# A change to a kernel

A Trainium2 kernel in raw Bass. Each change is traced through the code before it is run; then its result is given, and at the end why.

## The inputs

From the reference program:

~~~python
kernel_name = 'mk_xattn_ffn_d2_seqx_r8_b5cb1b'
~~~

The reference program's inputs, by name, type and shape:

~~~text
x: float32 [4, 512, 128]
ctx_1024: float32 [4, 77, 128]
mask_Bx1xSxS2_ik1: int32 [4, 1, 512, 77]
L0_xattn_W_q: float32 [128, 128]
L0_xattn_b_q: float32 [128]
L0_xattn_W_k: float32 [128, 128]
L0_xattn_b_k: float32 [128]
L0_xattn_W_v: float32 [128, 128]
L0_xattn_b_v: float32 [128]
L0_xattn_W_o: float32 [128, 128]
L0_xattn_b_o: float32 [128]
L0_ffn_ln1_g: float32 [128]
L0_ffn_ln1_b: float32 [128]
L0_ffn_ln2_g: float32 [128]
L0_ffn_ln2_b: float32 [128]
L0_ffn_wq: float32 [128, 128]
L0_ffn_bq: float32 [128]
L0_ffn_wk: float32 [128, 128]
L0_ffn_bk: float32 [128]
L0_ffn_wv: float32 [128, 128]
L0_ffn_bv: float32 [128]
L0_ffn_wo: float32 [128, 128]
L0_ffn_bo: float32 [128]
L0_ffn_gate_w: float32 [128, 8]
L0_ffn_gate_b: float32 [8]
L0_ffn_w1: float32 [8, 128, 512]
L0_ffn_b1: float32 [8, 512]
L0_ffn_w2: float32 [8, 512, 128]
L0_ffn_b2: float32 [8, 128]
L1_xattn_Wq: float32 [128, 128]
L1_xattn_bq: float32 [128]
L1_xattn_Wkv: float32 [128, 256]
L1_xattn_bkv: float32 [256]
L1_xattn_Wo: float32 [128, 128]
L1_xattn_bo: float32 [128]
L1_ffn_w_router: float32 [128]
L1_ffn_W1: float32 [128, 512]
L1_ffn_b1: float32 [512]
L1_ffn_W2: float32 [512, 128]
L1_ffn_b2: float32 [128]
~~~

## The kernel

This version passes the check below. Parts that the changes do not touch are left out, as marked.

~~~python
from contextlib import ExitStack
import concourse.bass as bass
from concourse import mybir
F32 = mybir.dt.float32
BF16 = mybir.dt.bfloat16
I32 = mybir.dt.int32
ALU = mybir.AluOpType
ACT = mybir.ActivationFunctionType
AX = mybir.AxisListType
B, S, D, SC = 4, 512, 128, 77
H = 16
DK = D // H
P = 128
NT = S // P
G, HG = 4, 4
NE, F = 8, 512
NF = F // P
TOPK = S // 2
EPS = 1e-5
PROD = 9 * DK
ALIBI = 6
CORNER = S - (S - SC) - 1
BIG = 2.0 ** 60
QSCALE = DK ** -0.5
MAXROW = P - 3
SCP = 96
W_NAMES = ["q0", "k0", "v0", "o0", "q1", "k1", "v1", "o1", "q2", "k2", "v2", "o2"]
C_NAMES = ["bq0", "bk0", "bq1", "bk1", "bq2", "bk2", "g1", "c1", "g2", "c2"]
R_NAMES = ["bv0", "bo0", "bv1", "bo1", "bv2", "bo2", "fb2", "router"]
RING = 3
NPROBS = [8, 4]
LEAD = 8
KINDS = {
# ... lines 34 to 57 left out
    "strips": (None, [("act", 0.5)], ["pv"]),
    "stats": (None, [("dve", 1.9), ("pool", 1.0)], ["attn", "acc", "load", "norm"]),
    "norm": (None, [("dve", 0.9)], ["stats"]),
    "residual": (None, [("pool", 1.0)], []),
    "base": (None, [("dve", 0.6)], []),
    "down": (None, [("pe", 0.9)], ["up", "fup"]),
# ... lines 64 to 68 left out
USES_RING = {k for k, kind in KINDS.items() if kind[0]}
class Step:
    def __init__(self, st, kind, a=0, x=0):
        self.st, self.kind, self.a, self.x = st, kind, a, x
        self.n, self.bank, self.freed = 0, None, None
def attention_steps(st, a):
# ... lines 75 to 78 left out
    def add(kind, x=0):
        steps.append(Step(st, kind, a, x))
    def take(n):
        nonlocal emitted
        for _ in range(n):
            if emitted < groups * per:
                add("max", emitted)
            emitted += 1
            if a == 1:
                if emitted % per == 0 and emitted <= groups * per:
                    add("parts", emitted // per - 1)
                if emitted % per == 3 and per < emitted < (groups + 1) * per:
                    add("rows", emitted // per - 1)
    if a == 1:
# ... lines 93 to 98 left out
    for e in range(total + 12):
        if e < total:
            add("exp", e)
            if a == 1:
                take(1)
        if e >= 5 and (e - 5) % HG == 0 and (e - 5) // HG < total // HG:
            k = (e - 5) // HG
            add("pv", k)
            if (k + 1) % (exps // HG) == 0:
                add("strips", (k + 1) // (exps // HG) - 1)
        if e >= exps + 4 and (e - exps - 4) % exps == 3 and (e - exps - 4) // exps < groups:
            add("heads", (e - exps - 4) // exps)
    have = {s.x for s in steps if s.kind == "heads"}
# ... lines 112 to 117 left out
def stream_steps(st):
    steps = []
    def add(kind, a=0, x=0):
        steps.append(Step(st, kind, a, x))
# ... lines 122 to 146 left out
    else:
# ... lines 148 to 160 left out
        tiles = [(e, f) for e in range(NE) for f in range(NF)]
        for n, (e, f) in enumerate(tiles):
            if n + 2 < len(tiles):
                add("up", 0, tiles[n + 2])
# ... lines 165 to 192 left out
    ring = [s for s in steps if s.kind in USES_RING]
    for u, s in enumerate(ring):
        s.bank = u % RING
        if u >= RING:
            before = ring[u - RING]
            s.freed = (KINDS[before.kind][0], before.n + 1)
        else:
            before = [b for v, b in enumerate(ring) if v % RING == s.bank][-1]
            s.freed = (KINDS[before.kind][0], 0)
    return steps, seen
STEPS, TOTAL = zip(*[stream_steps(st) for st in range(2)])
def merged():
# ... lines 205 to 209 left out
    def start(q):
        ready = [done[q.st].get(k, 0.0) for k in KINDS[q.kind][2]]
        if q.kind == "exp" and q.a == 1:
            ready = [starts.get(("rows", q.x // (HG * NT)), 0.0)]
        if q.bank is not None:
            ready.append(bank_free[q.st].get(q.bank, 0.0))
        engine = KINDS[q.kind][1][0][0]
        return max([free.get(engine, 0.0)] + ready)
    while any(at[st] < len(STEPS[st]) for st in range(2)):
        ways = [(start(STEPS[st][at[st]]), at[st] / len(STEPS[st]), st) for st in range(2) if at[st] < len(STEPS[st])]
        when, _, st = min(ways)
# ... lines 221 to 228 left out
        done[st][q.kind] = when
        if q.kind == "rows" and q.a == 1:
            starts["rows", q.x] = when
        if q.bank is not None:
            bank_free[st][q.bank] = when
    return order
def find(st, kind, a=None, x=None):
    return next(s for s in STEPS[st] if s.kind == kind and a in (None, s.a) and x in (None, s.x))
def build(nc, t):
    ctx = ExitStack()
    def sb(name, shape, dt=F32):
        return ctx.enter_context(nc.sbuf_tensor(name, shape, dt))
    def bank(name):
        return ctx.enter_context(nc.psum_tensor(name, [P, 512], F32))
    def sem(name):
        return ctx.enter_context(nc.semaphore(name))
    with ctx:
        w_sb = sb("w_sb", [P, len(W_NAMES), D])
        W = {n: w_sb[:, k, :] for k, n in enumerate(W_NAMES)}
        c_sb = sb("c_sb", [P, len(C_NAMES)])
        C = {n: c_sb[:, k:k + 1] for k, n in enumerate(C_NAMES)}
        qbias = sb("qbias", [P, 3])
        r_sb = sb("r_sb", [P, len(R_NAMES), D])
        R = {n: r_sb[:, k, :] for k, n in enumerate(R_NAMES)}
# ... lines 253 to 263 left out
        eye4 = sb("eye4", [SC, HG, SC], BF16)
        lower = sb("lower", [P, P])
        falling = sb("falling", [P, NE])
        halfneg = sb("halfneg", [P, NT])
        slopes = sb("slopes", [SC, 3, H, SC], BF16)
        corner = sb("corner", [SC, P], BF16)
        x0 = sb("x0", [P, NT, D])
        x1 = sb("x1", [P, NT, D])
        u1 = sb("u1", [P, NT, D])
        y = sb("y", [P, NT, D])
        x2 = sb("x2", [P, NT, D])
        x3 = sb("x3", [P, NT, D])
        mask_in = sb("mask_in", [P, NT, SC], I32)
        mask_neg = sb("mask_neg", [P, NT, SC], BF16)
        maskT = sb("maskT", [SCP, S], BF16)
        logit = sb("logit", [P, NT, NE])
        top = sb("top", [P, NT])
        hot = sb("hot", [P, NT, NE])
        pick = sb("pick", [P, NT, NE])
        hotT = sb("hotT", [NE, S])
        score = sb("score", [P, NT])
        junk = sb("junk", [P, S])
        counts = sb("counts", [P, NT, 3])
        rank = sb("rank", [P, NT])
        esig = sb("esig", [P, NT])
        weight = sb("weight", [P, NT])
        kp = sb("kp", [P, 3, S], BF16)
        qst01 = sb("qst01", [P, H, S], BF16)
        qst = [qst01, qst01, sb("qst2", [P, H, S], BF16)]
        kst = [sb("kst0", [P, H, SCP], BF16), sb("kst1", [P, H, S], BF16), sb("kst2", [P, H, SCP], BF16)]
        vx = [sb("vx0", [SCP, 1, H, 32]), sb("vx1", [P, NT, H, 32]), sb("vx2", [SCP, 1, H, 32])]
        class Stream:
            def __init__(self, st):
                def own(name, shape, dt=F32):
                    return sb(f"{name}_{st}", shape, dt)
                self.z = own("z", [P, NT, D])
                self.zT = own("zT", [P, S])
                self.res = own("res", [P, NT, D])
                self.stats = own("stats", [P, NT, 6])
                self.meanvar = own("meanvar", [P, NT, 2])
                self.vareps = own("vareps", [P, NT])
                self.rstd = own("rstd", [P, NT])
                self.lin = own("lin", [P, S])
                self.rest = own("rest", [P, S])
                self.qp = own("qp", [P, 3, S], BF16)
                self.ctx_in = own("ctx_in", [SC, D])
                self.ctxT = own("ctxT", [P, SC])
                self.kc = own("kc", [P, SC])
                self.kcr = own("kcr", [P, SC])
                self.kcp = own("kcp", [P, 3, SC], BF16)
                self.negmax = own("negmax", [P, NT, H])
                self.negrest = own("negrest", [P, NT, H])
                self.negp = own("negp", [P, NT, 3, H], BF16)
                self.mT = own("mT", [3 * H, S], BF16)
                self.probs = own("probs", [P, NPROBS[st], S])
                self.strips = self.lin
                self.rden = own("rden", [P, NT, HG])
                self.ring = [bank(f"ring{st}_{k}") for k in range(RING)]
                self.acc = bank(f"acc{st}")
        streams = [Stream(0), Stream(1)]
        mid = streams[1].probs
        counted = {
            "sync": "x_loaded ctx_loaded mask_loaded kctx_filled q_filled k_filled rows_filled stored",
            "tensor": "for_act for_dve max_scores scores for_mid pv_done down_done",
            "scalar": "act_took probs mid strips_ready sig_ready",
            "vector": "dve_took max_taken mask_num var_ready z_ready split_done kctx_parts kctx_lin max_parts "
                      "base_ready acc_done score_ready weight_ready summed out_ready",
            "gpsimd": "rstd_ready res_ready",
        }
        batch_counts = [{
            "x_loaded": 16 * (1 - st), "ctx_loaded": 16, "mask_loaded": 16 * (1 - st), "kctx_filled": 16 * 9,
            "stored": 16 * st, "q_filled": 16 * 9 * (2 - st), "k_filled": 16 * 9 * (1 - st),
            "rows_filled": 16 * sum(q.kind == "rows" for q in STEPS[st]),
            "for_act": TOTAL[st]["act_took"], "for_dve": TOTAL[st]["dve_took"], "max_scores": TOTAL[st]["max_taken"],
            "scores": TOTAL[st]["probs"], "for_mid": TOTAL[st].get("mid", 0), "pv_done": TOTAL[st]["pv"],
            "down_done": TOTAL[st].get("down", 0), "strips_ready": G * (2 - st), "sig_ready": st,
            "mask_num": 1 - st, "var_ready": 3, "z_ready": 3, "split_done": TOTAL[st]["split"], "kctx_parts": 1,
            "kctx_lin": 1, "max_parts": TOTAL[st]["parts"], "base_ready": st, "acc_done": NE * st,
            "score_ready": st, "weight_ready": st, "summed": st, "out_ready": st,
            "rstd_ready": 3, "res_ready": TOTAL[st]["residual"],
            "act_took": TOTAL[st]["act_took"], "dve_took": TOTAL[st]["dve_took"], "max_taken": TOTAL[st]["max_taken"],
            "probs": TOTAL[st]["probs"], "mid": TOTAL[st].get("mid", 0),
        } for st in range(2)]
        signals = [{n: sem(f"{n}_{st}") for names in counted.values() for n in names.split()} for st in range(2)]
        sig0, sig1 = signals
        per_batch = {signals[st][n]: count for st in range(2) for n, count in batch_counts[st].items()}
        consts, consts2, ones, cleared, cleared1, padded, pool_chain, qbias_ready, dma_order = (
            sem(n) for n in ("consts", "consts2", "ones", "cleared", "cleared1", "padded", "pool_chain",
                             "qbias_ready", "dma_order"))
        chains = [sem(f"dve_chain{k}") for k in range(3)]
        def start_at_one(eng, name):
            for st in range(2):
                for n in counted[name].split():
                    eng.sem_inc(signals[st][n], 1)
        def counter(eng):
            def at(semaphore, b, count):
                per = per_batch[semaphore]
                if isinstance(b, int):
                    return per * b + (1 + count)
                value = eng.alloc_register()
                eng.reg_add(value, eng.to_reg(per * b), 1 + count)
                return value
            return at
        def run(eng, body):
            for q in STEPS[0]:
                body(0, q, 0)
            with eng.Fori(0, B - 1) as j:
                for q in merged():
                    body(j + 1 if q.st == 0 else j, q, 1)
            for q in STEPS[1]:
                body(B - 1, q, 2)
        N_CONST, N_CONST2 = 7, 16
        block = ctx.enter_context(nc.Block())
        @block.sync
        def _(sp):
            start_at_one(sp, "sync")
            def constants():
                for dst, name in [(ident, "ident"), (halfneg, "halfneg"), (c_sb, "c"), (w_sb, "w"),
                                  (identb, "identb"), (eye4, "eye4")]:
                    sp.dma_start(dst[:], t[name]).then_inc(consts, 16)
                sp.dma_start(r_sb[:], t["r"].partition_broadcast(P)).then_inc(consts, 16)
                sp.wait_ge(cleared, 3)
                sp.wait_ge(cleared1, 3)
                sp.dma_start(kst[0][MAXROW:P, :, 0:SC], t["kones"][:, :, 0:SC]).then_inc(ones, 16)
                sp.dma_start(kst[1][MAXROW:P], t["kones"]).then_inc(ones, 16)
                sp.dma_start(kst[2][PROD:PROD + ALIBI, :, 0:SC], t["kalibi"]).then_inc(consts2, 16)
                sp.dma_start(kst[2][MAXROW:P, :, 0:SC], t["kones"][:, :, 0:SC]).then_inc(consts2, 16)
                sp.dma_start(qst[2][PROD:PROD + ALIBI], t["qalibi"]).then_inc(consts2, 16)
                sp.dma_start(gate_b[:], t["gate_b"].partition_broadcast(P)).then_inc(consts2, 16)
                for dst, name in [(slopes, "slopes"), (corner, "corner"), (fb1, "fb1"), (b1, "b1"), (b2, "b2"),
                                  (gate_w, "gate_w"), (lower, "lower"), (falling, "falling"), (w1, "w1"), (w2, "w2"),
                                  (fw1, "fw1"), (fw2, "fw2")]:
                    sp.dma_start(dst[:], t[name]).then_inc(consts2, 16)
            def spread(dst, parts, width, filled, is_query):
                for i3 in range(3):
                    for j3 in range(3):
                        row = (i3 * 3 + j3) * DK
                        to = dst[row:row + DK, :, 0:width]
                        sp.dma_start(to.rearrange("d h t -> d (h t)") if width == S else to,
                                     parts[:, i3 if is_query else j3, :]).then_inc(filled, 16)
            at = counter(sp)
            def body(b, q, section):
                st, v, sig = q.st, streams[q.st], signals[q.st]
                if q.kind == "load":
                    took = at(sig["for_act"], b, 0)
                    if st == 0:
                        masked, added = at(sig["mask_num"], b, 0), at(sig["res_ready"], b, 0)
                        sp.wait_ge(sig["mask_num"], masked)
                        sp.wait_ge(sig["res_ready"], added)
                    sp.wait_ge(sig["for_act"], took)
                    sp.sem_inc(dma_order, 1)
                    if st == 0:
                        sp.dma_start(x0[:], t["x"][bass.ds(b, 1)].rearrange("o (t p) d -> p (o t) d", p=P))\
                            .then_inc(sig0["x_loaded"], 16)
                    sp.dma_start(v.ctx_in[:], t["ctx"][bass.ds(b, 1)].rearrange("o k d -> (o k) d"))\
                        .then_inc(sig["ctx_loaded"], 16)
                    if st == 0:
                        sp.dma_start(mask_in[:], t["mask"][bass.ds(b, 1)].rearrange("o e (t p) k -> p (o e t) k", p=P))\
                            .then_inc(sig0["mask_loaded"], 16)
                    if section == 0:
                        constants()
                elif q.kind == "ctxsplit":
                    sp.wait_ge(sig["kctx_parts"], at(sig["kctx_parts"], b, 1))
                    spread(kst[2 * st], v.kcp, SC, sig["kctx_filled"], False)
                elif q.kind == "split":
                    sp.wait_ge(sig["split_done"], at(sig["split_done"], b, q.n + 1))
                    if q.x == 0:
                        spread(qst[q.a], v.qp, S, sig["q_filled"], True)
                    else:
                        spread(kst[1], kp, S, sig["k_filled"], False)
                elif q.kind == "rows":
                    nh, h0 = (HG, q.x * HG) if q.a == 1 else (H, 0)
                    sp.wait_ge(sig["act_took"], at(sig["act_took"], b, q.n + 1))
                    sp.dma_start(qst[q.a][MAXROW:P, h0:h0 + nh].rearrange("p h t -> p (h t)"),
                                 v.mT[0:3 * nh, :]).then_inc(sig["rows_filled"], 16)
                elif q.kind == "out":
                    sp.wait_ge(sig1["out_ready"], at(sig1["out_ready"], b, 1))
                    sp.sem_inc(dma_order, 1)
                    sp.dma_start(t["out"][bass.ds(b, 1)].rearrange("o (t p) d -> p (o t) d", p=P), x3[:])\
                        .then_inc(sig1["stored"], 16)
            run(sp, body)
            sp.wait_ge(sig1["stored"], 1 + 16 * B)
        @block.gpsimd
        def _(pool):
            start_at_one(pool, "gpsimd")
            for a in range(3):
                nc.gpsimd.memset(vx[a][:], 0.0).then_inc(pool_chain, 1)
            pool.wait_ge(pool_chain, 3)
            for a in range(3):
                nc.gpsimd.memset(vx[a][0:(P if a == 1 else SC), :, :, DK:DK + 1], 1.0).then_inc(padded, 1)
            pool.wait_ge(padded, 3)
            for k, clear in enumerate((kst[1][P // 2:P], kst[2][:], qst[2][P // 2:P])):
                if k:
                    pool.wait_ge(cleared1, k)
                nc.gpsimd.memset(clear.bitcast(I32), 0).then_inc(cleared1, 1)
            pool.wait_ge(cleared1, 3)
            pool.wait_ge(consts, 16 * N_CONST)
            at = counter(pool)
            def body(b, q, _):
                st, v, sig = q.st, streams[q.st], signals[q.st]
                if q.kind == "stats":
                    pool.wait_ge(sig["var_ready"], at(sig["var_ready"], b, q.n + 1))
                    nc.gpsimd.tensor_tensor(v.rstd[:], v.vareps[:], halfneg[:], ALU.pow)\
                        .then_inc(sig["rstd_ready"], 1)
                elif q.kind == "residual":
                    if q.a == 0:
                        pool.wait_ge(sig0["x_loaded"], at(sig0["x_loaded"], b, 16))
                        pool.wait_ge(sig0["dve_took"], at(sig0["dve_took"], b, 0))
                    elif q.a == 1:
                        pool.wait_ge(sig0["z_ready"], at(sig0["z_ready"], b, 2))
                        pool.wait_ge(sig0["dve_took"], at(sig0["dve_took"], b, find(0, "attn", 0).n + 1))
                    else:
                        pool.wait_ge(sig1["acc_done"], at(sig1["acc_done"], b, NE))
                        pool.wait_ge(sig1["dve_took"], at(sig1["dve_took"], b, 0))
                    x = [x0, u1, x2][q.a]
                    nc.gpsimd.tensor_tensor(v.res[:], x[:], R[f"bo{q.a}"].unsqueeze(1).to_broadcast([P, NT, D]),
                                            ALU.add)\
                        .then_inc(sig["res_ready"], 1)
            run(pool, body)
        @block.scalar
        def _(act):
            start_at_one(act, "scalar")
            act.wait_ge(consts, 16 * N_CONST)
            act.wait_ge(cleared, 3)
            act.wait_ge(qbias_ready, 1)
            at = counter(act)
            def body(b, q, _):
                st, v, sig = q.st, streams[q.st], signals[q.st]
                if KINDS[q.kind][0] == "act_took":
                    src = v.ring[q.bank]
                    src_b = src[:, 0:256].bitcast(BF16)
                    act.wait_ge(sig["for_act"], at(sig["for_act"], b, q.n + 1))
                    if q.kind == "ctx":
                        ins = nc.scalar.activation(v.ctxT[:], src[:, 0:SC], ACT.Copy)
                    elif q.kind == "mask":
                        ins = nc.scalar.activation(maskT[0:SC], src_b[0:SC, :], ACT.Copy)
                    elif q.kind == "z" and (st, q.a) in ((0, 1), (1, 0)):
                        g, c = ("g1", "c1") if st == 0 else ("g2", "c2")
                        ins = nc.scalar.activation(v.zT[:], src[:], ACT.Identity, bias=C[c], scale=C[g])
                    elif q.kind in ("z", "o"):
                        ins = nc.scalar.activation(v.zT[:], src[:], ACT.Copy)
                    elif q.kind in ("q", "k"):
                        act.wait_ge(sig["split_done"], at(sig["split_done"], b, find(st, "split", q.a, q.kind == "k").n))
                        if q.kind == "q":
                            ins = nc.scalar.activation(v.lin[:], src[:], ACT.Identity, bias=qbias[:, q.a:q.a + 1],
                                                       scale=QSCALE)
                        else:
                            ins = nc.scalar.activation(v.lin[:], src[:], ACT.Identity, bias=C["bk1"])
                    elif q.kind == "rows":
                        nh = HG if q.a == 1 else H
                        rows = find(st, "parts", q.a, q.x).n
                        act.wait_ge(sig["rows_filled"], at(sig["rows_filled"], b, 16 * rows))
                        ins = nc.scalar.activation(v.mT[0:3 * nh, :], src_b[0:3 * nh, :], ACT.Copy)
                    elif q.kind == "hot":
                        ins = nc.scalar.activation(hotT[:], src[0:NE, :], ACT.Copy)
                    ins.then_inc(sig["act_took"], 1)
                elif q.kind == "exp":
                    rows = P if q.a == 1 else SCP
                    act.wait_ge(sig["scores"], at(sig["scores"], b, q.n + 1))
                    act.wait_ge(sig["pv_done"], at(sig["pv_done"], b, max(q.n - NPROBS[st] + HG, 0) // HG))
                    nc.scalar.activation(v.probs[0:rows, q.n % NPROBS[st]], v.ring[q.bank][0:rows, :], ACT.Exp)\
                        .then_inc(sig["probs"], 1)
                elif q.kind == "strips":
                    groups = G * (q.a if st == 0 else 0) + q.x
                    last = find(st, "pv", q.a, (q.x + 1) * (NT if q.a == 1 else 1) - 1)
                    act.wait_ge(sig["pv_done"], at(sig["pv_done"], b, last.n + 1))
                    before = [s for s in STEPS[st] if s.kind == "heads"]
                    act.wait_ge(sig["for_dve"], at(sig["for_dve"], b, before[groups - 1].n + 1 if groups else 0))
                    nc.scalar.activation(v.strips[:], v.acc[:], ACT.Copy).then_inc(sig["strips_ready"], 1)
                elif q.kind == "up":
                    act.wait_ge(sig["for_mid"], at(sig["for_mid"], b, q.n + 1))
                    act.wait_ge(sig1["down_done"], at(sig1["down_done"], b, max(q.n - NF + 1, 0)))
                    e, f = q.x
                    nc.scalar.activation(mid[:, f], v.ring[q.bank][:], ACT.Relu, bias=b1[:, e, f:f + 1])\
                        .then_inc(sig["mid"], 1)
                elif q.kind == "fup":
                    act.wait_ge(sig["for_mid"], at(sig["for_mid"], b, q.n + 1))
                    nc.scalar.activation(mid[:, q.x], v.ring[q.bank][:], ACT.Gelu_apprx_tanh, bias=fb1[:, q.x:q.x + 1])\
                        .then_inc(sig["mid"], 1)
                elif q.kind == "score":
                    act.wait_ge(sig1["score_ready"], at(sig1["score_ready"], b, 1))
                    nc.scalar.activation(esig[:], score[:], ACT.Exp, scale=-1.0).then_inc(sig1["sig_ready"], 1)
            run(act, body)
        @block.tensor
        def _(pe):
            start_at_one(pe, "tensor")
            pe.wait_ge(consts, 16 * N_CONST)
            pe.wait_ge(padded, 3)
            pe.wait_ge(cleared, 3)
            waited = [False]
            def transposes(dst, src, eye):
                for k in range(NT):
                    ins = nc.tensor.transpose(dst[:, k * P:(k + 1) * P], src(k), eye)
                return ins
            at = counter(pe)
            def body(b, q, section):
                st, v, sig = q.st, streams[q.st], signals[q.st]
                if st == 1 and not waited[0]:
                    waited[0] = True
                    pe.wait_ge(consts2, 16 * N_CONST2)
                a, x = q.a, q.x
                if q.kind in USES_RING:
                    pe.wait_ge(signals[st][q.freed[0]], at(signals[st][q.freed[0]], b, q.freed[1]))
                    dst = v.ring[q.bank]
                    dst_b = dst[:, 0:256].bitcast(BF16)
                if q.kind == "ctx":
                    pe.wait_ge(sig["ctx_loaded"], at(sig["ctx_loaded"], b, 16))
                    nc.tensor.transpose(dst[:, 0:SC], v.ctx_in[:], ident[0:SC, 0:SC]).then_inc(sig["for_act"], 1)
                elif q.kind == "ctxkv":
                    pe.wait_ge(sig["act_took"], at(sig["act_took"], b, find(st, "ctx").n + 1))
                    nc.tensor.matmul(dst[:, 0:SC], W[f"k{2 * st}"], v.ctxT[:], start=True, stop=True)
                    nc.tensor.matmul(dst[0:SC, D:2 * D], v.ctxT[:], W[f"v{2 * st}"], start=True, stop=True)\
                        .then_inc(sig["for_dve"], 1)
                elif q.kind == "mask":
                    pe.wait_ge(sig0["mask_num"], at(sig0["mask_num"], b, 1))
                    transposes(dst_b[0:SC], lambda k: mask_neg[:, k, :], identb[:]).then_inc(sig["for_act"], 1)
                elif q.kind == "z":
                    norm = [[0, 2], [0, None, 1, 2]][st][a]
                    pe.wait_ge(sig["z_ready"], at(sig["z_ready"], b, norm + 1))
                    transposes(dst, lambda k: v.z[:, k, :], ident[:]).then_inc(sig["for_act"], 1)
                elif q.kind in ("q", "k"):
                    pe.wait_ge(sig["act_took"], at(sig["act_took"], b, find(st, "z", a).n + 1))
                    nc.tensor.matmul(dst[:], W[f"{q.kind}{a}"], v.zT[:], start=True, stop=True)\
                        .then_inc(sig["for_act"], 1)
                elif q.kind == "v":
                    for k in range(NT):
                        ins = nc.tensor.matmul(dst[:, k * P:(k + 1) * P], v.zT[:, k * P:(k + 1) * P], W["v1"],
                                               start=True, stop=True, skip_group_check=True)
                    ins.then_inc(sig["for_dve"], 1)
                elif q.kind == "max":
                    if section == 0 and x == 0:
                        pe.wait_ge(ones, 16 * 2)
                    if x == 0:
                        pe.wait_ge(sig["q_filled"], at(sig["q_filled"], b, 16 * 9 * (1 + (a == 1))))
                        filled = sig["k_filled"] if a == 1 else sig["kctx_filled"]
                        pe.wait_ge(filled, at(filled, b, 16 * 9))
                    if a == 1:
                        h, k = divmod(x, NT)
                        ins = nc.tensor.matmul(dst[:], qst[1][0:MAXROW, h, k * P:(k + 1) * P], kst[1][0:MAXROW, h, :],
                                               start=True, stop=True)
                    else:
                        g, k = divmod(x, NT)
                        first = True
                        if a == 0:
                            if x == 0:
                                pe.wait_ge(sig0["act_took"], at(sig0["act_took"], b, find(0, "mask").n + 1))
                            nc.tensor.matmul(dst[:, 0:HG * SC], maskT[0:SC, k * P:(k + 1) * P], eye4[:],
                                             start=True, stop=False, skip_group_check=True)
                            first = False
                        elif k == NT - 1:
                            for part in range(3):
                                nc.tensor.matmul(dst[:, 0:HG * SC], corner[:], slopes[:, part, g * HG:(g + 1) * HG, :],
                                                 start=(part == 0), stop=False, skip_group_check=True)
                            first = False
                        for c in range(HG):
                            h = g * HG + c
                            ins = nc.tensor.matmul(dst[:, c * SC:(c + 1) * SC], qst[a][0:MAXROW, h, k * P:(k + 1) * P],
                                                   kst[a][0:MAXROW, h, 0:SC], start=first and c == 0, stop=True,
                                                   skip_group_check=True)
                    ins.then_inc(sig["max_scores"], 1)
                elif q.kind == "rows":
                    nh = HG if a == 1 else H
                    pe.wait_ge(sig["max_parts"], at(sig["max_parts"], b, find(st, "parts", a, x).n + 1))
                    for k in range(NT):
                        cols = v.negp[:, k].rearrange("p a h -> p (a h)")
                        for r0 in range(0, 3 * nh, 32):
                            r1 = min(3 * nh, r0 + 32)
                            ins = nc.tensor.transpose(dst_b[r0:r1, k * P:(k + 1) * P], cols[:, r0:r1], identb[:])
                    ins.then_inc(sig["for_act"], 1)
                elif q.kind == "exp":
                    if a == 1:
                        g, k, c = x // (HG * NT), x % (HG * NT) // HG, x % HG
                        if x % (HG * NT) == 0:
                            pe.wait_ge(sig["rows_filled"], at(sig["rows_filled"], b, 16 * (find(st, "parts", 1, g).n + 1)))
                    else:
                        g, k, c = x // HG, 0, x % HG
                        if x == 0:
                            pe.wait_ge(sig["rows_filled"], at(sig["rows_filled"], b, 16 * (find(st, "parts", a, 0).n + 1)))
                    m = P if a == 1 else SCP
                    h = g * HG + c
                    if a == 0:
                        nc.tensor.matmul(dst[0:m], identb[0:SCP, 0:SCP], maskT[:], start=True, stop=False,
                                         skip_group_check=True)
                    ins = nc.tensor.matmul(dst[0:m], kst[a][:, h, k * P:k * P + m], qst[a][:, h, :],
                                           start=a != 0, stop=True, skip_group_check=a != 1)
                    if a == 2:
                        for part in range(3):
                            ins = nc.tensor.matmul(dst[0:SC, S - CORNER:S], slopes[:, part, h, :],
                                                   corner[:, P - CORNER:P], start=False, stop=True,
                                                   skip_group_check=True)
                    ins.then_inc(sig["scores"], 1)
                elif q.kind == "pv":
                    pe.wait_ge(sig["probs"], at(sig["probs"], b, HG * (q.n + 1)))
                    g, k = divmod(x, NT) if a == 1 else (x, 0)
                    if k == 0:
                        pe.wait_ge(sig["strips_ready"], at(sig["strips_ready"], b, G * (a if st == 0 else 0) + g))
                        if g == 0:
                            vstep = find(st, "v", 1) if a == 1 else find(st, "ctxkv")
                            pe.wait_ge(sig["dve_took"], at(sig["dve_took"], b, vstep.n + 1))
                            if st == 1:
                                pe.wait_ge(sig1["acc_done"], at(sig1["acc_done"], b, NE))
                    m = P if a == 1 else SCP
                    for c in range(HG):
                        ins = nc.tensor.matmul(v.acc[32 * c:32 * c + 32, :], vx[a][:, k, g * HG + c, :],
                                               v.probs[0:m, (HG * q.n + c) % NPROBS[st], :], start=k == 0,
                                               stop=(k == NT - 1 or a != 1))
                    ins.then_inc(sig["pv_done"], 1)
                elif q.kind == "heads":
                    pe.wait_ge(sig["strips_ready"], at(sig["strips_ready"], b, G * (a if st == 0 else 0) + x + 1))
                    transposes(dst, lambda k: v.strips[:, k * P:(k + 1) * P], ident[:])\
                        .then_inc(sig["for_dve"], 1)
                elif q.kind == "o":
                    pe.wait_ge(sig["dve_took"], at(sig["dve_took"], b, find(st, "heads", a, G - 1).n + 1))
                    transposes(dst, lambda k: v.z[:, k, :], ident[:]).then_inc(sig["for_act"], 1)
                elif q.kind == "attn":
                    pe.wait_ge(sig["act_took"], at(sig["act_took"], b, find(st, "o", a).n + 1))
                    for k in range(NT):
                        ins = nc.tensor.matmul(dst[:, k * P:(k + 1) * P], v.zT[:, k * P:(k + 1) * P], W[f"o{a}"],
# ... lines 682 to 707 left out
                elif q.kind == "down":
                    e, f = x
                    pe.wait_ge(sig1["mid"], at(sig1["mid"], b, q.n + 1))
                    if f == 0:
                        if a == 0 and e == 0:
                            pe.wait_ge(sig1["summed"], at(sig1["summed"], b, 0))
                        elif a == 0:
# ... lines 715 to 718 left out
                    for k in range(NT):
                        ins = nc.tensor.matmul(v.acc[:, k * P:(k + 1) * P], mid[:, f, k * P:(k + 1) * P], weights,
                                               start=(f == 0 and k == 0), stop=(f == NF - 1), skip_group_check=True)
                    ins.then_inc(sig1["down_done"], 1)
                elif q.kind == "rank":
                    pe.wait_ge(sig1["score_ready"], at(sig1["score_ready"], b, 1))
                    transposes(dst, lambda k: score[:, k:k + 1].to_broadcast([P, P]), ident[:])\
                        .then_inc(sig1["for_dve"], 1)
            run(pe, body)
        @block.vector
        def _(dve):
            for clear in (kst[0][:], qst01[P // 2:P]):
                nc.vector.memset(clear.bitcast(I32), 0).then_inc(cleared, 1)
            nc.vector.memset(maskT[P // 2:SCP].bitcast(I32), 0).then_inc(cleared, 1)
            start_at_one(dve, "vector")
            dve.wait_ge(consts, 16 * N_CONST)
            dve.wait_ge(cleared, 3)
            nc.vector.tensor_scalar(qbias[:, 0:1], C["bq0"], QSCALE, None, ALU.mult)
            nc.vector.tensor_scalar(qbias[:, 1:2], C["bq1"], QSCALE, None, ALU.mult)
            nc.vector.tensor_scalar(qbias[:, 2:3], C["bq2"], QSCALE, None, ALU.mult).then_inc(qbias_ready, 1)
            dve.wait_ge(padded, 3)
            waited = [False]
            links = [0, 0, 0]
            LINKS = 91
            at = counter(dve)
            def body(b, q, section):
                st, v, sig = q.st, streams[q.st], signals[q.st]
                if st == 1 and not waited[0]:
                    waited[0] = True
                    dve.wait_ge(consts2, 16 * N_CONST2)
                def link(ins):
                    links[section] += 1
                    ins.then_inc(chains[section], 1)
                    turn = (b - 1 if st == 0 else b) if section == 1 else 0
                    dve.wait_ge(chains[section], LINKS * turn + links[section])
                def split(parts, src, rest):
                    link(nc.vector.tensor_copy(parts(0), src))
                    link(nc.vector.tensor_tensor(rest, src, parts(0), ALU.subtract))
                    link(nc.vector.tensor_copy(parts(1), rest))
                    return nc.vector.tensor_tensor(parts(2), rest, parts(1), ALU.subtract)
# ... lines 759 to 762 left out
                if q.kind == "mask":
                    dve.wait_ge(sig0["mask_loaded"], at(sig0["mask_loaded"], b, 16))
                    dve.wait_ge(sig0["for_act"], at(sig0["for_act"], b, 0))
                    nc.vector.tensor_scalar(mask_neg[:], mask_in[:], 0, -BIG, ALU.is_equal, ALU.mult)\
                        .then_inc(sig0["mask_num"], 1)
                elif q.kind == "ctxkv":
                    dve.wait_ge(sig["kctx_parts"], at(sig["kctx_parts"], b, 0))
# ... lines 770 to 779 left out
                elif q.kind == "stats":
                    xin = [[x0, x1, u1], [y, x2, x3]][st][a]
                    if (st, a) == (0, 0):
                        dve.wait_ge(sig0["x_loaded"], at(sig0["x_loaded"], b, 16))
                    elif (st, a) == (0, 1):
                        dve.wait_ge(sig0["dve_took"], at(sig0["dve_took"], b, find(0, "attn", 0).n + 1))
                    elif (st, a) == (1, 0):
                        dve.wait_ge(sig0["dve_took"], at(sig0["dve_took"], b, find(0, "attn", 1).n + 1))
                    elif (st, a) == (1, 1):
                        dve.wait_ge(sig1["acc_done"], at(sig1["acc_done"], b, NE))
# ... lines 790 to 857 left out
                elif q.kind == "attn":
                    dve.wait_ge(sig["res_ready"], at(sig["res_ready"], b, find(st, "residual", a).n + 1))
                    dst = [x1, y, x3][a]
                    if st == 0 and section:
                        dve.wait_ge(sig1["base_ready"], at(sig1["base_ready"], b - 1, 1))
                        dve.wait_ge(sig1["z_ready"], at(sig1["z_ready"], b - 1, 1))
# ... lines 864 to 867 left out
                elif q.kind == "base":
                    dve.wait_ge(sig1["res_ready"], at(sig1["res_ready"], b, 0))
                    nc.vector.tensor_tensor(x2[:], x1[:], y[:], ALU.add).then_inc(sig1["base_ready"], 1)
                elif q.kind == "logit":
# ... lines 872 to 933 left out
                elif q.kind == "out":
# ... lines 935 to 940 left out
                    ins.then_inc(sig1["out_ready"], 1)
            run(dve, body)
            assert links[1] == LINKS, links
def shape_constants():
    import numpy as np
    bf = np.dtype("bfloat16")
    def parts(a):
        out, rest = [], a.astype(np.float32)
        for _ in range(3):
            p = rest.astype(bf)
            out.append(p)
            rest = rest - p.astype(np.float32)
        return out
# ... lines 954 to 957 left out
    q_lin = parts(slope[:, None] * toks[None, :])
    one_k, one_q = np.ones((H, SC), bf), np.ones((H, S), bf)
    toks3 = toks[S - P:]
    return {
# ... lines 962 to 968 left out
        "falling": np.tile(np.arange(NE, 0, -1).astype(np.float32), (P, 1)),
        "halfneg": np.full((P, NT), -0.5, np.float32),
        "kones": np.ones((3, H, S), bf),
        "kalibi": np.stack(k_lin + [one_k] * 3),
        "qalibi": np.stack([one_q] * 3 + q_lin),
    }
def kernel(**inputs):
# ... lines 976 to 1003 left out
    tensors = {k: nc.dram_tensor(f"in_{k}", v.shape, mybir.dt.from_np(v.dtype), kind="ExternalInput").ap()
               for k, v in arrays.items()}
    tensors["out"] = nc.dram_tensor("out_dram", (B, S, D), F32, kind="ExternalOutput").ap()
# ... lines 1007 to 1010 left out
~~~

## The check

Each version is built for the chip and then run in the instruction-level simulator with its race detector on. The run must end, and the outputs must be finite and agree with the reference within bounds. A version can fail by a data race, a semaphore race, a deadlock, NaN or inf, wrong values, a read of memory that it has not written, or a refusal by the build. The simulator fills memory that was never written with NaN and refuses most reads of bytes that still belong to an earlier tile.

## Change 1, to the kernel above

~~~diff
--- before.py
+++ after.py
@@ -347,8 +347,8 @@
         signals = [{n: sem(f"{n}_{st}") for names in counted.values() for n in names.split()} for st in range(2)]
         sig0, sig1 = signals
         per_batch = {signals[st][n]: count for st in range(2) for n, count in batch_counts[st].items()}
-        consts, consts2, ones, cleared, cleared1, padded, pool_chain, qbias_ready, dma_order = (
-            sem(n) for n in ("consts", "consts2", "ones", "cleared", "cleared1", "padded", "pool_chain",
+        consts, consts2, ones, ones1, cleared, cleared1, padded, pool_chain, qbias_ready, dma_order = (
+            sem(n) for n in ("consts", "consts2", "ones", "ones1", "cleared", "cleared1", "padded", "pool_chain",
                              "qbias_ready", "dma_order"))
         chains = [sem(f"dve_chain{k}") for k in range(3)]
         def start_at_one(eng, name):
@@ -383,9 +383,10 @@
                     sp.dma_start(dst[:], t[name]).then_inc(consts, 16)
                 sp.dma_start(r_sb[:], t["r"].partition_broadcast(P)).then_inc(consts, 16)
                 sp.wait_ge(cleared, 3)
+                sp.dma_start(kst[0][MAXROW:P, :, 0:SC], t["kones"][:, :, 0:SC]).then_inc(ones, 16)
+            def constants_of_later_steps():
                 sp.wait_ge(cleared1, 3)
-                sp.dma_start(kst[0][MAXROW:P, :, 0:SC], t["kones"][:, :, 0:SC]).then_inc(ones, 16)
-                sp.dma_start(kst[1][MAXROW:P], t["kones"]).then_inc(ones, 16)
+                sp.dma_start(kst[1][MAXROW:P], t["kones"]).then_inc(ones1, 16)
                 sp.dma_start(kst[2][PROD:PROD + ALIBI, :, 0:SC], t["kalibi"]).then_inc(consts2, 16)
                 sp.dma_start(kst[2][MAXROW:P, :, 0:SC], t["kones"][:, :, 0:SC]).then_inc(consts2, 16)
                 sp.dma_start(qst[2][PROD:PROD + ALIBI], t["qalibi"]).then_inc(consts2, 16)
@@ -436,6 +437,8 @@
                     sp.wait_ge(sig["act_took"], at(sig["act_took"], b, q.n + 1))
                     sp.dma_start(qst[q.a][MAXROW:P, h0:h0 + nh].rearrange("p h t -> p (h t)"),
                                  v.mT[0:3 * nh, :]).then_inc(sig["rows_filled"], 16)
+                    if section == 0 and q.a == 0:
+                        constants_of_later_steps()
                 elif q.kind == "out":
                     sp.wait_ge(sig1["out_ready"], at(sig1["out_ready"], b, 1))
                     sp.sem_inc(dma_order, 1)
@@ -451,15 +454,9 @@
             pool.wait_ge(pool_chain, 3)
             for a in range(3):
                 nc.gpsimd.memset(vx[a][0:(P if a == 1 else SC), :, :, DK:DK + 1], 1.0).then_inc(padded, 1)
-            pool.wait_ge(padded, 3)
-            for k, clear in enumerate((kst[1][P // 2:P], kst[2][:], qst[2][P // 2:P])):
-                if k:
-                    pool.wait_ge(cleared1, k)
-                nc.gpsimd.memset(clear.bitcast(I32), 0).then_inc(cleared1, 1)
-            pool.wait_ge(cleared1, 3)
             pool.wait_ge(consts, 16 * N_CONST)
             at = counter(pool)
-            def body(b, q, _):
+            def body(b, q, section):
                 st, v, sig = q.st, streams[q.st], signals[q.st]
                 if q.kind == "stats":
                     pool.wait_ge(sig["var_ready"], at(sig["var_ready"], b, q.n + 1))
@@ -592,7 +589,7 @@
                     ins.then_inc(sig["for_dve"], 1)
                 elif q.kind == "max":
                     if section == 0 and x == 0:
-                        pe.wait_ge(ones, 16 * 2)
+                        pe.wait_ge([ones, ones1][a], 16)
                     if x == 0:
                         pe.wait_ge(sig["q_filled"], at(sig["q_filled"], b, 16 * 9 * (1 + (a == 1))))
                         filled = sig["k_filled"] if a == 1 else sig["kctx_filled"]
~~~

### Trace

1. The hunks in order.
 - Semaphores: a new `ones1` is added to the list of names and to the tuple. Both lists now hold ten entries.
 - `constants()` on the sync queue: it now ends after `wait_ge(cleared, 3)` and the `kst[0]` ones transfer, which increments `ones`. The rest moves into `constants_of_later_steps()`, which opens with `wait_ge(cleared1, 3)`. The `kst[1]` ones transfer now increments `ones1`.
 - Sync `rows`: in section 0 with `q.a == 0`, the new function is called after the `qst` transfer.
 - gpsimd: `pool.wait_ge(padded, 3)`, the loop of three memsets on `kst[1][P // 2:P]`, `kst[2][:]` and `qst[2][P // 2:P]` with their `cleared1` increments, and the closing wait on `cleared1` are removed. The third parameter of `body` is renamed from `_` to `section`.
 - tensor `max`: `wait_ge(ones, 16 * 2)` becomes `wait_ge([ones, ones1][a], 16)`.

2. Semaphore names. The tuple reads consts, consts2, ones, ones1, cleared, cleared1, padded, pool_chain, qbias_ready, dma_order, and the generator's strings follow the same order. Each name gets its own semaphore, so there is no shift. This hunk is sound.

3. The early `kst[0]` ones transfer. Is it still ordered after the clear of `kst[0]`? The vector queue issues `memset(clear.bitcast(I32), 0).then_inc(cleared, 1)` for `kst[0][:]` and `qst01[P // 2:P]`, and a third one for `maskT`. All three increments are needed to reach 3, so `sp.wait_ge(cleared, 3)` covers the `kst[0]` memset. The `cleared1` wait concerned other tensors, so dropping it from in front of this transfer loses nothing for `kst[0]`.

4. The count on `ones`. One transfer now adds 16, and the tensor queue waits for 16 when `a` is 0. The Trainium skill, on its DMA page, says that only the full 16 of a transfer shows that all its data has landed. There is one transfer on this semaphore, so 16 is exact. `ones1` likewise has one transfer and one wait of 16. If `a` were 2 the list would be indexed out of range, so can that happen? The guard is `section == 0 and x == 0`. Section 0 runs only `STEPS[0]`, stream 0, whose attentions are a = 0 and a = 1: `G * (a if st == 0 else 0)` and `find(0, "attn", 1)` treat stream 0 as holding those two, and `norm` lists `[0, 2]` for it. Stream 1 enters in section 1. The index stays within the list as far as the printed lines show.

5. The count on `consts2`. The moved function holds `kalibi`, `kones` for `kst[2]`, `qalibi` and `gate_b`, which is 4, and a list of 12 names. That makes 16 transfers, and `N_CONST2` is 16. `N_CONST` is 7: six in the first list and the `r_sb` broadcast. Both agree.

6. The removed gpsimd block. Which increments and waits went with it? Increments: three `then_inc(cleared1, 1)`, one for each memset. Waits removed: `pool.wait_ge(cleared1, k)` and `pool.wait_ge(cleared1, 3)`, along with `pool.wait_ge(padded, 3)`. Wait that remains: `sp.wait_ge(cleared1, 3)`, the first line of `constants_of_later_steps`.
 Does anything replace the increments? The new parameter `section` suggests memsets issued from inside the gpsimd `body`. The printed body has only `stats` and `residual` branches, and neither uses `section` or `cleared1`. The diff adds no line after the renamed `def`: its hunk goes from 15 lines to 9, which is six removed and none added net, and the next hunk's start moves from 592 to 589, which is +3 from the sync hunks and -6 from this one. So no unseen insertion lies between them.

7. Could another engine raise `cleared1`? The vector prologue increments `cleared`, a different semaphore. The `start_at_one` calls touch only names in `counted`, and `cleared1` is not among them. In the version before the change, the gpsimd loop itself supplied all three counts that its waits of 1, 2 and 3 needed. Parts of the vector and tensor bodies are left out; no printed line of any engine increments `cleared1` after the change, so its value stays 0.

8. Running the sync queue by hand in section 0, b = 0. `load` issues x0, ctx and mask, then `constants()`: seven `consts` transfers, the `cleared` wait (met), and the `kst[0]` ones. Later come `ctxsplit`, `split` and the a = 0 `rows` step, whose place in the list is in `attention_steps`, partly left out. After that step's transfer, `constants_of_later_steps()` is called and the queue stops at `sp.wait_ge(cleared1, 3)` with value 0. Everything behind it on that queue, including the a = 1 `split` transfers and the store of `out`, is never issued.

9. Does anything go wrong before that point? The a = 0 part of the tensor queue needs `ones` at 16, `q_filled` and `kctx_filled`, all issued before the block. The a = 0 `exp` reads all rows of `kst[0]` and `qst01`: `kst[0]` is wholly cleared. In `qst01`, rows 0 to 71 are filled by `spread` (9 x 8 rows), and rows 64 to 127 were cleared. So these reads are of written bytes.

10. Would the now uncleared `kst[1]`, `kst[2]` and `qst[2]` be read as never-written memory first? The `kst[1]` rows from 72 to 124 have no writer any more; the a = 1 `max` would read `kst[1][0:MAXROW]`. Its first trip waits on `ones1` >= 16, and that transfer sits behind the blocked wait. So the tensor queue stops there and never issues that matmul. The a = 1 `exp` follows on the same queue. Stream 1 needs `consts2` at 256, also behind the block. The unwritten reads are real but unreachable.

11. If the a = 0 `rows` step somehow did not exist in the left-out lines, the function would never be called, `ones1` would never rise, and the tensor queue would stop at the same `max` wait at the latest. The result does not depend on that placement.

12. The gpsimd queue without the `padded` wait. Its next work, `rstd` and `res`, touches no `vx` bytes. The tensor and vector queues keep `wait_ge(padded, 3)`. This removal is harmless.

13. Weighing. The first fault met, on every schedule, is the wait on `cleared1` >= 3 with no increment left, followed by the tensor queue's wait on `ones1`. The uncleared rows of `kst[1]`, `kst[2]` and `qst[2]` rank second because they lie behind those waits. The expected result is a stop with the sync, tensor and dependent queues waiting for ever.

Verdict before the run: it deadlocks (chance of passing: 2 in 100).

### Result

The version deadlocked.

~~~text
DeadlockException: Deadlock detected!
simulate(): machine quiescent with 6 timeline(s) still parked — deadlock:
  The program has branches, so an instruction said to be still to come may never run.
  Core 0: SP is stuck at I-107 (DMACopy, kernel.py:389): cleared1 (Sem179) is 0 and must be >= 3. Nothing found on this core adds to it.
  Core 0: PE is stuck at I-2365 (EventSemaphore, just before kernel.py:599): ones1 (Sem177) is 0 and must be >= 16. SP I-107 (DMACopy, kernel.py:389) would add 16, but SP is stuck at it.
  Core 0: DVE is stuck at I-5634 (EventSemaphore, just before kernel.py:828): max_scores_0 (Sem110) is 17 and must be >= 18. PE I-2366 (Matmult, kernel.py:599) would add 1, but comes 1 instruction after I-2365, where PE is stuck; 143 more instructions would add to it.
  Core 0: ACT is stuck at I-536 (EventSemaphore, just before kernel.py:513): for_act_0 (Sem108) is 10 and must be >= 11. PE I-2408 (Matmult, kernel.py:628) would add 1, but comes 24 instructions after I-2365, where PE is stuck; 18 more instructions would add to it.
  Core 0: PL is stuck at I-375 (TensorTensor, kernel.py:463): var_ready_0 (Sem123) is 4 and must be >= 5. DVE I-5878 (TensorScalarPtr, kernel.py:797) would add 1, but comes 125 instructions after I-5634, where DVE is stuck; 2 more instructions would add to it.
~~~

## Trying a fix

Steps 7 and 8 found it: SP I-107 waits for cleared1 >= 3 at value 0, since the removed loop held all three increments. Step 10 accounts for PE I-2365 on ones1 = 0. The DVE, ACT and PL lines follow from PE; the sixth timeline is not listed.

~~~diff
--- before.py
+++ after.py
@@ -477,4 +477,10 @@
                                             ALU.add)\
                         .then_inc(sig["res_ready"], 1)
+                    if section == 0 and q.a == 0:
+                        for k, clear in enumerate((kst[1][P // 2:P], kst[2][:], qst[2][P // 2:P])):
+                            if k:
+                                pool.wait_ge(cleared1, k)
+                            nc.gpsimd.memset(clear.bitcast(I32), 0).then_inc(cleared1, 1)
+                        pool.wait_ge(cleared1, 3)
             run(pool, body)
         @block.scalar
~~~

Three memsets after the a = 0 residual of section 0 bring cleared1 to exactly 3 once. That residual and the stats before it need nothing behind the SP wait, because DVE got past attn 0, which itself needs res_ready. The ones, kalibi and qalibi transfers stay behind the clears, and PE behind ones1 or consts2. The left-out step order is a small risk: an a = 1 split ahead of the a = 0 rows would race, which its dependence on x1 makes unlikely. Chance of passing: 92 in 100.

The patched version failed with a data race.

~~~text
RaceCondition: Serialization hazard (Pool instruction with Q7 core 4 writing SBUF partitions 64-79 then Pool instruction with Q7 core 0 writing SBUF partitions 64-79): the earlier instruction is Pool instruction #13 and engine Pool is only synchronized with Pool instructions through #10 when the current instruction issues; two Q7 cores both reading, or both writing, the same 16 SBUF partitions at the same time can corrupt data and hang the Pool engine (seen on trn2 hardware). Make the Pool engine wait for the earlier instruction's completion before it issues the current one.
Earlier instruction:
I-355 :  PL TensorTensor wait:S[dve_took_0]>=1 out=[dt.float32@res_0_set:[[512, 128], [1, 512]]] in=[dt.float32@x0_set:[[512, 128], [1, 512]], dt.float32@r_sb_set+128:[[1024, 128], [0, 4], [1, 128]]] op=AluOpType.add  update:S[res_ready_0]++1
Current instruction:
[cut]
~~~

### A second try, on top of the first

The deadlock is not reported any more; the patch fell short in placing the clears straight behind an unfinished Pool instruction. Instruction #13 is I-355, the a = 0 residual add into res_0, whose core 4 writes partitions 64-79. The cut line likely names the memset of kst[1][P // 2:P]: it starts at partition 64, so its core 0 writes those same partitions. The wait on cleared1 is skipped at k = 0, so Pool is synchronized only through #10. The removed wait on padded had served here in the prologue. This repair supplies a wait for the add itself: res_ready_0 at q.n + 1, raised by I-355. An old padded wait would not cover #13. The later memsets and the next body step keep their cleared1 waits.

~~~diff
--- before.py
+++ after.py
@@ -478,4 +478,5 @@
                         .then_inc(sig["res_ready"], 1)
                     if section == 0 and q.a == 0:
+                        pool.wait_ge(sig["res_ready"], at(sig["res_ready"], b, q.n + 1))
                         for k, clear in enumerate((kst[1][P // 2:P], kst[2][:], qst[2][P // 2:P])):
                             if k:
~~~

The wait asks for 1 + q.n + 1 on res_ready_0, which the add just issued reaches, so it cannot deadlock. Each Q7 core takes its instructions in order, so the finished add also covers any rstd before it. The three memsets remain chained, and the last wait on 3 protects the next step. The remaining risk is a left-out order of the a = 1 split or a further hidden race. Chance of passing: 91 in 100.

The patched version passed the check.

The pass bears out both faults, and the two patches together cure them; the patched version was not run on a chip. It clears all three regions before `cleared1` reaches 3. Pool gives up running on past the a = 0 add: it waits for the add and then for every memset. After the a = 0 `stats`, behind a wait on `rstd_ready`, would be another place (not tried). In the first forecast, "The ones, kalibi and qalibi transfers stay behind the clears" fails for `kst[0]`, whose transfer precedes `sp.wait_ge(cleared1, 3)`.

## Why change 1 failed

A wait needs increments that still exist: before the change the gpsimd loop supplied them. A chip would hang too (not run): the rule comes from the code, a wait for 3 on a semaphore that nothing raises, and the Trainium skill's page on debugging hangs lists unsatisfiable semaphore waits as a cause of hangs.

The second fault came with the first patch. The Q7 cores are counted from the operand's start partition, and program order does not hold one core back for another. A Pool instruction that starts at another partition than an earlier, unfinished one therefore has to wait for that one's completion where it makes another core write (or read) the same 16 partitions, as here. `pool.wait_ge(padded, 3)` did this in the prologue.

The trace in hindsight. The forecast before the run was right, and by the real cause. Steps 6 and 7 decided it, and they hold; the line-number shift of -6 and +3 ruled out an unseen insertion. Step 8's stop of the sync queue and step 10's stop of the tensor queue both match the message.

The result settles the doubt of step 11: the a = 0 `rows` step exists, since SP reached the wait. It also supports step 7, which rested partly on left-out lines of the vector and tensor bodies.

The unwritten rows in step 10 were not reached in this run; the patched version does not have them, because the memsets are back. Step 12 calls the removed `padded` wait harmless, which holds for that version. Once the clears were put back behind the residual add, a wait in that role was needed again, and the first try's forecast of 92 missed it.

To carry over. When a block that raises a semaphore is removed or moved to another place, count the increments that remain against every wait kept on that semaphore, and check that the block's writes were really added elsewhere.
